# A change to a kernel

A Trainium2 kernel in raw Bass for eight cores. Each change is traced through the code before it is run; then its result is given, and at the end why.

## The inputs

From the reference program:

~~~python
kernel_name = 'mk_macaron_d1_jaxref_1024_c74e7c'
~~~

The reference program's inputs, by name, type and shape, before any split over the cores:

~~~text
L0_attn_x: float32 [8, 4096, 1024]
L0_attn_w: float32 [1024]
L0_attn_u: float32 [1024]
L0_attn_mix_k: float32 [1024]
L0_attn_mix_v: float32 [1024]
L0_attn_mix_r: float32 [1024]
L0_attn_Wk: float32 [1024, 1024]
L0_attn_Wv: float32 [1024, 1024]
L0_attn_Wr: float32 [1024, 1024]
L0_attn_Wo: float32 [1024, 1024]
L0_ffn_w_gate: float32 [4096, 1024]
L0_ffn_w_up: float32 [4096, 1024]
L0_ffn_w_down: float32 [1024, 4096]
~~~

## The kernel

This version passes the check below. Parts that the changes do not touch are left out, as marked.

~~~python
import contextlib
import numpy as np
import concourse.bass as bass
import concourse.mybir as mybir
from concourse.bass_utils import run_bass_kernel_spmd
F32 = mybir.dt.float32
BF16 = mybir.dt.bfloat16
F16 = mybir.dt.float16
F8 = mybir.dt.float8e4
ALU = mybir.AluOpType
ACT = mybir.ActivationFunctionType
AXX = mybir.AxisListType.X
P = 128
NEG = -1.0e30
RMAGIC = 12582912.0
HMAGIC = 1536.0
def _flat(t):
    return int(np.prod(t.shape[1:]))
def ap2(t, off, n, pcnt=P):
    return bass.AP(t, off, [[_flat(t), pcnt], [1, n]])
def ap3(t, off, d1, s1, d2, s2=1, pcnt=P):
    return bass.AP(t, off, [[_flat(t), pcnt], [s1, d1], [s2, d2]])
class Sig:
    def __init__(self, nc, ctx, name, table):
        self.sem = ctx.enter_context(nc.semaphore(name))
        self.n = 0
        self.whole = name in table
        self.at = table.setdefault(name, {})
    def tick(self, key=None, by=1):
        self.n += by
        if key is not None:
            self.at[key] = self.n
        return self.sem
    def val(self, key):
        return self.at[key] if self.whole else self.at.get(key, 1)
def build_pass(table, T, C, II):
    NCT = C // P
    TT = 512
    NSUB = TT // P
    NT = T // TT
    IW = 512
    NIW = II // IW
    NIC = II // P
    NST = NIW * NSUB
    ND = 8
    NJ = NIC // ND
    NW = 11
    NW0 = 5
    NFIRST = 3
    UB = 4096
    XW = TT + 16
    KD = 4
    NSLOT = NCT + 2
    SUM_BANK = (0, 1, 6)
    SLOT_FIRST = {0: 0, 1: 2, 2: 5, 3: 8, 4: 11, 5: 14, 6: 17, 7: 20, 8: 23, 9: 26}
    SLOT_LATER = {4: 0, 5: 5, 6: 10, 7: 15, 8: 20, 9: 24}
    nc = bass.Bass("TRN2", target_bir_lowering=False, dynamic_dma_scratch_size=1024)
    x_in = nc.dram_tensor("x", [T, C], F32, kind="ExternalInput").ap()
    out = nc.dram_tensor("out", [T, C], F32, kind="ExternalOutput").ap()
    wf_in = nc.dram_tensor("Wffn", [24, P, UB], F32, kind="ExternalInput").ap()
    wa_in = nc.dram_tensor("Watt", [16, P, UB // 2], F32, kind="ExternalInput").ap()
    prm_d = nc.dram_tensor("prm", [P, 5 * NCT], F32, kind="ExternalInput").ap()
    scr_f = nc.dram_tensor("scr_f", [24, P, UB], F8, kind="Internal").ap()
    scr_a = nc.dram_tensor("scr_a", [16, P, UB // 2], BF16, kind="Internal").ap()
    scr_x1 = nc.dram_tensor("scr_x1", [T, C], F32, kind="Internal").ap()
    scr_x2 = nc.dram_tensor("scr_x2", [T, C], F32, kind="Internal").ap()
    ctx = contextlib.ExitStack()
    with ctx:
        def sbt(name, shape, dt=F32):
            return ctx.enter_context(nc.sbuf_tensor(name, shape, dt))
        def sig(name):
            return Sig(nc, ctx, name, table)
        dv = sig("dve_done")
        ac = sig("act_done")
        pe = sig("pe_done")
        po = sig("pool_done")
        prm_in = sig("params_landed")
# ... lines 78 to 80 left out
        at_st = [sig(f"attn_chunk_stored{i}") for i in range(2)]
        w_in = [sig(f"unit_landed{i}") for i in range(NW)]
        x_ld = sig("x_landed")
        x_st = sig("x_stored")
# ... lines 85 to 87 left out
        psA = ctx.enter_context(nc.psum_tensor("psA", [P, 8, 512], F32))
        def psum(bank, n, pcnt=P):
            return ap2(psA, bank * 512, n, pcnt)
        prm = sbt("prm_sb", [P, 5 * NCT])
        wneg = sbt("wneg", [P, NCT])
# ... lines 93 to 114 left out
        dsc = [sbt(f"dsc{f}", [P, NSUB]) for f in range(2)]
        hm = sbt("hm", [P, NSUB, NIW // 2 + 1])
        ha = sbt("ha", [P, NSUB])
        wkd = sbt("wkd", [P, 1])
        prepd = sbt("prepd", [P, 1])
        hs = sbt("hs", [P, NSUB])
        xs = sbt("xs", [P, NSUB, C])
        xqT = sbt("xqT", [P, NCT, TT], F16)
        sctx = contextlib.ExitStack()
        def sb0(name, shape, dt=F32):
            return sctx.enter_context(nc.sbuf_tensor(name, shape, dt))
        atf = [sb0(f"atf{i}", [P, UB // 2]) for i in range(2)]
        atb = [sb0(f"atb{i}", [P, UB // 2], BF16) for i in range(2)]
        sctx.close()
        sctx = contextlib.ExitStack()
        atw = sb0("atw", [P, UB])
        junk = sb0("junk", [P, UB], F16)
        sctx.close()
        kvr_sb = [sbt(nm, [P, NCT, TT], F16) for nm in ("k_sb", "v_sb", "sr_sb")]
        k_sb, v_sb, sr_sb = kvr_sb
        sctx = contextlib.ExitStack()
        ring = [sb0(f"ring{i}", [P, UB // 2], BF16) for i in range(NW0)]
        gate = [sb0(f"gate{i}", [P, IW]) for i in range(4)]
        lctx = contextlib.ExitStack()
        cen0 = [lctx.enter_context(nc.sbuf_tensor(f"cen0{i}", [P, C], F32)) for i in range(NSUB)]
        xq0 = [lctx.enter_context(nc.sbuf_tensor(f"xq0{i}", [P, C], F16)) for i in range(NSUB)]
        lctx.close()
        hbuf = sb0("hbuf", [P, NSUB, II], F16)
        wctx = contextlib.ExitStack()
        def sb1(name, shape, dt=F32):
            return wctx.enter_context(nc.sbuf_tensor(name, shape, dt))
        wch = [ap2(sb1(f"wch{i}", [P, UB]), 0, UB) for i in range(6)] + [ap2(atw, 0, UB), ap2(xs, 0, UB)]
        qf = sb1("qf", [P, UB], F16)
        q8 = [sb1(f"q8{i}", [P, UB], F8) for i in range(2)]
        wctx.close()
        ring += [sb0(f"ring{i}", [P, UB // 2], BF16) for i in range(NW0, NW)]
        ring8 = [r.bitcast(F8) for r in ring]
        hqT = sb0("hqT", [P, NIC, TT], F16)
        xnT = sb0("xnT", [P, NCT, XW], BF16)
        lrp = [sb0(f"lrp{i}", [P, NCT, TT], BF16) for i in range(2)]
        rwk = lrp[1]
        wctx = contextlib.ExitStack()
        ob = sb1("ob", [P, TT + 1])
        pb = sb1("pb", [P, TT + 1])
        qb = sb1("qb", [P, TT + 1])
        bv = sb1("bv", [P, TT])
        eb = [sb1(f"eb{i}", [P, 3, TT]) for i in range(2)]
        dn = [sb1(f"dn{i}", [P, TT]) for i in range(2)]
        nm = [sb1(f"nm{i}", [P, TT]) for i in range(2)]
        wctx.close()
        wctx = contextlib.ExitStack()
        cen = [sb1(f"cen{i}", [P, C]) for i in range(NSUB)]
        xq = [sb1(f"xq{i}", [P, C], F16) for i in range(NSUB)]
        xn = [sb1(f"xn{i}", [P, C], BF16) for i in range(NSUB)]
        wctx.close()
        sctx.close()
        units = []
        for r in range(NT + 1):
            if r < NT:
                units += [("gu0", r, k) for k in range(2 * NIW)]
            if r >= 1:
                units += [("wo", r - 1, k) for k in range(4)]
            if r < NT:
                units += [("dn0", r, k) for k in range(ND)]
            if r >= 1:
                units += [("gu1", r - 1, k) for k in range(2 * NIW)]
            if r < NT:
                units += [("kvr", r, k) for k in range(12)]
            if r >= 1:
                units += [("dn1", r - 1, k) for k in range(ND)]
        unit_no = {u: n for n, u in enumerate(units)}
        N0 = 2 * NIW
        def slot(n):
            return n % NW0 if n < N0 else (5, 6, 7, 8, 9, 10, 1, 2, 3, 4, 0)[(n - N0) % NW]
        def before(n):
            if n < N0:
                return n - NW0
            return N0 - NW0 + n - N0 - (NW - NW0) if n < N0 + NW else n - NW
        def unit_src(ph, k):
            if ph in ("gu0", "gu1"):
                return scr_f[(k % 2) * 8 + k // 2, :, :]
            if ph in ("dn0", "dn1"):
                return scr_f[16 + k, :, :]
            if ph == "kvr":
                return scr_a[k, :, :]
            return scr_a[12 + k, :, :]
        def x_rows(t, i):
            return bass.AP(t.tensor, i * TT * C, [[C, P], [P * C, NSUB], [1, C]])
        def sync_prog(e):
            e.dma_start(prm[:], prm_d[:, :]).then_inc(prm_in.tick("all", 16), 16)
            e.dma_start(xs[:], x_rows(x_in, 0)).then_inc(x_ld.tick(("lnx", 0), 16), 16)
            def chunk(m):
                e.dma_start(wch[m % 8], wf_in[m, :, :]).then_inc(ch_in[m % 8].tick(m, 16), 16)
            def ternary_store(m):
                e.wait_ge(dv.sem, dv.val(("tern", m)))
                e.dma_start(scr_f[m, :, :], q8[m % 2][:]).then_inc(q8_st[m % 2].tick(m, 16), 16)
            def turn_xq(f, t, src=xq):
                for sub in range(NSUB):
                    e.wait_ge(dv.sem, dv.val(("xq", f, t, sub)))
                    e.dma_start_transpose(ap3(xqT, sub * P, NCT, TT, P), src[sub][:]
                                          ).then_inc(xqT_in[sub].tick((f, t), 16), 16)
            def turn_xn(t):
                for sub in range(NSUB):
                    e.wait_ge(dv.sem, dv.val(("xn", t, sub)))
                    e.dma_start_transpose(ap3(xnT, 16 + sub * P, NCT, XW, P), xn[sub][:]
                                          ).then_inc(xnT_in[sub].tick(t, 16), 16)
            def turn_hq(f, t, sub):
                e.wait_ge(dv.sem, dv.val(("hq", f, t, sub)))
                e.dma_start_transpose(ap3(hqT, sub * P, NIC, TT, P), ap2(hbuf, sub * II, II)
                                      ).then_inc(hqT_in[sub].tick((f, t), 16), 16)
            def after(ph, t, k):
                if ph in ("gu0", "gu1"):
                    f = int(ph == "gu1")
                    if k == 2 * NIW - 3:
                        turn_hq(f, t, 0)
                    if k == 2 * NIW - 2:
                        turn_hq(f, t, 1)
                    if k == 2 * NIW - 1:
                        turn_hq(f, t, 2)
                        turn_hq(f, t, 3)
                if ph == "dn0" and t >= 1 and k == 4:
                    turn_xq(1, t - 1)
                if ph == "wo" and t == NT - 1 and k == 3:
                    turn_xq(1, t)
                if ph == "gu0" and t == 0 and k == 15:
                    e.dma_start(xs[:], x_rows(x_in, 0)).then_inc(x_ld.tick(("d1", 0), 16), 16)
                if ph == "dn0" and t == 0 and k == ND - 1:
                    turn_xn(0)
                if ph == "gu1" and t + 1 < NT and k == 3:
                    turn_xn(t + 1)
                if ph == "kvr" and t + 1 < NT and k == 11:
                    turn_xq(0, t + 1)
                if ph == "gu0" and k == 1 and t >= 2:
                    e.wait_ge(dv.sem, dv.val(("dev", 1, t - 2, NSUB - 1)))
                    e.dma_start(x_rows(out, t - 2), xs[:]).then_inc(x_st.tick(("out", t - 2), 16), 16)
                if ph == "gu0" and k == 6 and t >= 1:
                    if t >= 2:
                        e.wait_ge(x_st.sem, x_st.val(("out", t - 2)))
                    else:
                        e.wait_ge(dv.sem, dv.val(("xread", 0, t)))
                    e.dma_start(xs[:], x_rows(scr_x1, t - 1)).then_inc(x_ld.tick(("wo", t - 1), 16), 16)
                if ph == "dn0" and k == 1 and t >= 1:
                    e.wait_ge(dv.sem, dv.val(("x2", t - 1, NSUB - 1)))
                    e.dma_start(x_rows(scr_x2, t - 1), xs[:]).then_inc(x_st.tick(("x2", t - 1), 16), 16)
                if ph == "dn0" and k == 5 and t >= 1:
                    e.wait_ge(dv.sem, dv.val(("xread", 1, t - 1)))
                    e.wait_ge(x_st.sem, x_st.val(("x2", t - 1)))
                    e.dma_start(xs[:], x_rows(x_in, t)).then_inc(x_ld.tick(("d1", t), 16), 16)
                r = t + 1 if ph == "gu1" else t
                if r < NT and ((ph == "gu1" and k == 1) or (ph == "kvr" and r == 0 and k == 0)):
                    e.wait_ge(dv.sem, dv.val(("dev", 0, r, NSUB - 1)))
                    e.dma_start(x_rows(scr_x1, r), xs[:]).then_inc(x_st.tick(("x1", r), 16), 16)
                if r + 1 < NT and ((ph == "gu1" and k == 10) or (ph == "kvr" and r == 0 and k == 3)):
                    e.wait_ge(dv.sem, dv.val(("xn", r, NSUB - 1)))
                    e.wait_ge(x_st.sem, x_st.val(("x1", r)))
                    e.dma_start(xs[:], x_rows(x_in, r + 1)).then_inc(x_ld.tick(("lnx", r + 1), 16), 16)
                if ph == "dn1" and t < NT - 1 and k == 1:
                    if t + 2 < NT:
                        e.wait_ge(dv.sem, dv.val(("xread", 0, t + 2)))
                    else:
                        e.wait_ge(dv.sem, dv.val(("xn", t + 1, NSUB - 1)))
                        e.wait_ge(x_st.sem, x_st.val(("x1", t + 1)))
                    e.wait_ge(x_st.sem, x_st.val(("x2", t)))
                    e.dma_start(xs[:], x_rows(scr_x2, t)).then_inc(x_ld.tick(("d2", t), 16), 16)
                if ph == "dn1" and t == NT - 2 and k == ND - 1:
                    e.wait_ge(dv.sem, dv.val(("dev", 1, t, NSUB - 1)))
                    e.dma_start(x_rows(out, t), xs[:]).then_inc(x_st.tick(("out", t), 16), 16)
                    e.wait_ge(x_st.sem, x_st.val(("out", t)))
                    e.dma_start(xs[:], x_rows(scr_x1, t + 1)).then_inc(x_ld.tick(("wo", t + 1), 16), 16)
            used_up = [0]
            def unit_load(n):
                ph, t, k = units[n]
                if before(n) >= 0:
                    e.wait_ge(pe.sem, pe.val(("unit", before(n))))
                    while used_up[0] <= before(n):
                        used_up[0] += 1
                        after(*units[used_up[0] - 1])
                if t == 0 and ph in ("gu0", "dn0"):
                    m = (k % 2) * 8 + k // 2 if ph == "gu0" else 16 + k
                    e.wait_ge(q8_st[m % 2].sem, q8_st[m % 2].val(m))
                if ph in ("kvr", "wo") and t == 0:
                    a = k + (12 if ph == "wo" else 0)
                    e.wait_ge(at_st[a % 2].sem, at_st[a % 2].val(a))
                dst = ring[slot(n)] if ph in ("kvr", "wo") else ring8[slot(n)]
                e.dma_start(dst[:], unit_src(ph, k)).then_inc(w_in[slot(n)].tick(n, 16), 16)
            for m in range(7):
                chunk(m)
            e.wait_ge(dv.sem, dv.val(("xread", 0, 0)))
            chunk(7)
            for m in range(16):
                if m < 8:
                    e.wait_ge(dv.sem, dv.val(("t1", m)))
                    chunk(m + 8)
                ternary_store(m)
                if m == 0:
                    turn_xq(0, 0, xq0)
                if 9 <= m <= 11:
                    unit_load(2 * (m - 9))
                    if m < 11:
                        unit_load(2 * (m - 9) + 1)
            for n in range(NW0, N0):
                unit_load(n)
                if n >= 11:
                    ternary_store(n + 5)
            for m in range(21, 24):
                ternary_store(m)
            e.wait_ge(dv.sem, dv.val("prep"))
            for n in range(N0, len(units)):
                unit_load(n)
            for n in range(len(units) - NW, len(units)):
                e.wait_ge(pe.sem, pe.val(("unit", n)))
                after(*units[n])
            e.wait_ge(dv.sem, dv.val(("dev", 1, NT - 1, NSUB - 1)))
            e.dma_start(x_rows(out, NT - 1), xs[:]).then_inc(x_st.tick(("out", NT - 1), 16), 16)
            e.wait_ge(x_st.sem, x_st.val(("out", NT - 1)))
        def gpsimd_prog(e):
            def own():
                e.wait_ge(po.sem, po.n)
            e.memset(mhalf[:], -0.5).then_inc(po.tick(), 1)
            def root(key):
                e.wait_ge(dv.sem, dv.val(("var", key)))
                var = ap3(mv, 1, NSUB, 2, 1)
                e.tensor_scalar(ve[:], var, 1.0e-5, None, ALU.add).then_inc(po.tick(), 1)
                own()
                e.tensor_tensor(ry[:], ve[:], mhalf[:], ALU.pow).then_inc(po.tick(), 1)
                own()
                e.tensor_tensor(rt[:], ry[:], ry[:], ALU.mult).then_inc(po.tick(), 1)
                own()
                e.tensor_tensor(rt[:], rt[:], ve[:], ALU.mult).then_inc(po.tick(), 1)
                own()
                e.tensor_scalar(rt[:], rt[:], -0.5, 1.5, ALU.mult, ALU.add).then_inc(po.tick(), 1)
                own()
                e.tensor_tensor(rstd[:], ry[:], rt[:], ALU.mult).then_inc(po.tick(("rstd", key)), 1)
            def cast(a):
                e.wait_ge(at_in[a % 2].sem, at_in[a % 2].val(a))
                if a >= 2:
                    e.wait_ge(at_st[a % 2].sem, at_st[a % 2].val(a - 2))
                e.tensor_copy(atb[a % 2][:], atf[a % 2][:]).then_inc(po.tick(("cast", a)), 1)
# ... lines 353 to 362 left out
        def scalar_prog(e):
            def own():
                e.wait_ge(ac.sem, ac.n)
            e.wait_ge(prm_in.sem, prm_in.val("all"))
            e.activation(wneg[:], ap2(prm, 0, NCT), ACT.Exp).then_inc(ac.tick("wexp"), 1)
            def abs_sum(m):
                e.wait_ge(ch_in[m % 8].sem, ch_in[m % 8].val(m))
                own()
                e.activation(junk[:], wch[m % 8], ACT.Abs, accum_out=red[:, m:m + 1]
                             ).then_inc(ac.tick(("abs", m)), 1)
            def scaled(m):
                if m % 8 == 0:
                    e.wait_ge(dv.sem, dv.val(("winv", m // 8)))
                if m % 2 and m < 16:
                    e.wait_ge(dv.sem, dv.val(("abs", m)))
                own()
                e.activation(wch[m % 8], wch[m % 8], ACT.Identity, bias=magic[:],
                             scale=winv[:, m // 8:m // 8 + 1]).then_inc(ac.tick(("scaled", m)), 1)
            for nb in range(0, 8, 2):
                abs_sum(nb)
            for m in range(8):
                scaled(m)
                if m in (2, 4, 6):
                    abs_sum(m + 6)
            abs_sum(14)
            def down_chunk(m):
                e.wait_ge(dv.sem, dv.val(("t1", m - 8)))
                e.dma_start(wch[m % 8], wf_in[m, :, :]).then_inc(ch_in[m % 8].tick(m, 16), 16)
            for m in range(8, 11):
                scaled(m)
            down_chunk(16)
            def prep_side(n):
                if n < 7:
                    down_chunk(17 + n)
                if n < 5:
                    scaled(11 + n)
                elif n < 19 and (n - 5) % 2 == 0:
                    abs_sum(16 + (n - 5) // 2)
                elif n == 18:
                    abs_sum(23)
                elif 20 <= n < 28:
                    scaled(16 + n - 20)
            def cast_load(a):
                if a >= 2:
                    e.wait_ge(po.sem, po.val(("cast", a - 2)))
                e.dma_start(atf[a % 2][:], wa_in[a, :, :]).then_inc(at_in[a % 2].tick(a, 16), 16)
            def cast_store(a):
                e.wait_ge(po.sem, po.val(("cast", a)))
                e.dma_start(scr_a[a, :, :], atb[a % 2][:]).then_inc(at_st[a % 2].tick(a, 16), 16)
            gate_free = [0] * 4
            def wkv_slot(t, i):
                if i < NCT:
                    b = i % 2
                    e.wait_ge(dv.sem, dv.val(("A", t, i)))
                    e.activation(ap2(eb[b], 0, 2 * TT), ap2(eb[b], 0, 2 * TT), ACT.Exp
                                 ).then_inc(ac.tick(), 1)
                if 1 <= i <= NCT:
                    b = (i - 1) % 2
                    e.wait_ge(dv.sem, dv.val(("B", t, i - 1)))
                    e.activation(dn[b][:], dn[b][:], ACT.Ln, bias=ones[:, 0:1]).then_inc(ac.tick(), 1)
                    own()
                    e.activation(dn[b][:], dn[b][:], ACT.Exp, scale=-1.0
                                 ).then_inc(ac.tick(("rec", t, i - 1)), 1)
                if i < NCT:
                    b = i % 2
                    e.activation(ap2(eb[b], 2 * TT, TT), ap2(eb[b], 2 * TT, TT), ACT.Sigmoid
                                 ).then_inc(ac.tick(("ex", t, i)), 1)
            def gu(f, t, side=None):
                for n in range(NST):
                    iw, sub = n // NSUB, n % NSUB
                    e.wait_ge(pe.sem, pe.val(("g", f, t, n)))
                    if gate_free[n % 4]:
                        e.wait_ge(dv.sem, gate_free[n % 4])
                    e.activation(gate[n % 4][:], psum(2 * (n % 4), IW), ACT.Silu,
                                 scale=gsc[f][:, sub:sub + 1]).then_inc(ac.tick(("gate", f, t, n)), 1)
                    gate_free[n % 4] = dv.val(("h", f, t, n))
                    if side is not None:
                        side(n)
            for r in range(NT + 1):
                s0 = KD if r >= 2 else 0
                starts = SLOT_LATER if r >= 2 else SLOT_FIRST
                def wkv_side(n):
                    for i in range(s0, NCT + 1):
                        if starts[i + 1] == n:
                            wkv_slot(r - 1, i)
                if r < NT:
                    gu(0, r, wkv_side if r >= 1 else prep_side)
                else:
                    for i in range(s0, NCT + 1):
                        wkv_slot(r - 1, i)
                if r >= 1:
                    gu(1, r - 1)
                if r == 0:
                    cast_load(0)
                    cast_load(1)
                    for a in range(16):
                        cast_store(a)
                        if a + 2 < 16:
                            cast_load(a + 2)
                    for i in range(2):
                        e.wait_ge(at_st[i].sem, at_st[i].val(14 + i))
                if r < NT:
                    for m in range(3):
                        for dch in range(NCT):
                            e.wait_ge(pe.sem, pe.val(("kvr", r, m, dch)))
                            e.activation(ap2(kvr_sb[m], dch * TT, TT), psum((m * NCT + dch) % 8, TT),
                                         ACT.Sigmoid if m == 2 else ACT.Copy
                                         ).then_inc(ac.tick(("kvr", r, m, dch)), 1)
                if 1 <= r < NT:
                    for i in range(KD):
                        wkv_slot(r, i)
        def vector_prog(e):
            def own():
                e.wait_ge(dv.sem, dv.n)
            e.memset(ones[:], 1.0).then_inc(dv.tick("ones"), 1)
            e.memset(magic[:], RMAGIC).then_inc(dv.tick(), 1)
            e.memset(stO[:], NEG).then_inc(dv.tick(), 1)
            e.memset(stP[:], 0.0).then_inc(dv.tick(), 1)
            e.memset(stQ[:], 0.0).then_inc(dv.tick(), 1)
            e.wait_ge(ac.sem, ac.val("wexp"))
            e.tensor_scalar(wneg[:], wneg[:], -1.0, None, ALU.mult).then_inc(dv.tick(), 1)
            def abs_sum(m):
                e.wait_ge(ch_in[m % 8].sem, ch_in[m % 8].val(m))
                e.tensor_reduce(red[:, m:m + 1], wch[m % 8], AXX, ALU.add,
                                apply_absolute_value=True).then_inc(dv.tick(("abs", m)), 1)
            def weight_mean(oi):
                e.wait_ge(ac.sem, ac.val(("abs", 8 * oi + (7 if oi == 2 else 6))))
                own()
                e.tensor_reduce(acc[:, oi:oi + 1], red[:, 8 * oi:8 * oi + 8], AXX, ALU.add
                                ).then_inc(dv.tick(("acc", oi)), 1)
                e.wait_ge(pe.sem, pe.val(("sum", oi)))
                e.tensor_scalar(wmean[:, oi:oi + 1], psum(SUM_BANK[oi], 1), 1.0 / (C * II), 1.0e-5,
                                ALU.mult, ALU.max).then_inc(dv.tick(("summed", oi)), 1)
                own()
                e.reciprocal(winv[:, oi:oi + 1], wmean[:, oi:oi + 1]).then_inc(dv.tick(("winv", oi)), 1)
                if oi < 2:
                    e.tensor_scalar(wk127[:, oi:oi + 1], wmean[:, oi:oi + 1], 1.0 / 127.0, None,
                                    ALU.mult).then_inc(dv.tick(), 1)
                else:
                    e.tensor_scalar(wkd[:], wmean[:, 2:3], 0.5, None, ALU.mult).then_inc(dv.tick(), 1)
            def ternary(m):
                b = m % 2
                own()
                e.wait_ge(ac.sem, ac.val(("scaled", m)))
                e.tensor_scalar(qf[:], wch[m % 8], RMAGIC, 1.0, ALU.subtract, ALU.min
                                ).then_inc(dv.tick(("t1", m)), 1)
                own()
                if m >= 2:
                    e.wait_ge(q8_st[b].sem, q8_st[b].val(m - 2))
                e.tensor_scalar(q8[b][:], qf[:], -1.0, None, ALU.max, saturate=False
                                ).then_inc(dv.tick(("tern", m)), 1)
            def prep_rest():
                for m in range(10, 16):
                    ternary(m)
                    yield
                for _ in range(12):
                    yield
                weight_mean(2)
                yield
                for m in range(16, 24):
                    ternary(m)
                    yield
                for i in range(2):
                    e.wait_ge(q8_st[i].sem, q8_st[i].val(22 + i))
                e.memset(prepd[:], 0.0).then_inc(dv.tick("prep"), 1)
            def stats(key):
                for sub in range(NSUB):
                    for j in range(2):
                        e.bn_stats(st6[:, sub, 6 * j:6 * j + 6], ap2(xs, sub * C + 512 * j, 512)
                                   ).then_inc(dv.tick(), 1)
                    yield
                own()
                for sub in range(NSUB):
                    e.bn_aggr(mv[:, sub, :], ap3(st6, sub * 12, 2, 6, 6)
                              ).then_inc(dv.tick(("var", key)), 1)
                yield
            def ln_quant(f, t, cen=cen, xq=xq):
                for _ in stats(("q", f, t)):
                    pass
                own()
                for sub in range(NSUB):
                    e.tensor_scalar(cen[sub][:], ap2(xs, sub * C, C), mv[:, sub, 0:1], None,
                                    ALU.subtract).then_inc(dv.tick(("xread", f, t)), 1)
                own()
                for sub in range(NSUB):
                    e.tensor_reduce(amax[:, sub:sub + 1], cen[sub][:], AXX, ALU.max,
                                    apply_absolute_value=True).then_inc(dv.tick(), 1)
                own()
                e.wait_ge(po.sem, po.val(("rstd", ("q", f, t))))
                e.tensor_tensor(amax[:], amax[:], rstd[:], ALU.mult).then_inc(dv.tick(), 1)
# ... lines 553 to 587 left out
            def ln_attn(t):
                r_now[0] = t
                own()
                if t:
                    e.tensor_copy(ap3(xnT, 15, NCT, XW, 1), ap3(xnT, 15 + TT, NCT, XW, 1)
                                  ).then_inc(dv.tick(), 1)
                else:
                    e.memset(ap3(xnT, 15, NCT, XW, 1), 0.0).then_inc(dv.tick(), 1)
                yield from stats(("n", t))
# ... lines 597 to 657 left out
            def wkv_C(t, ct):
                b = ct % 2
                own()
                e.wait_ge(ac.sem, ac.val(("rec", t, ct)))
                e.tensor_tensor(nm[b][:], nm[b][:], dn[b][:], ALU.mult).then_inc(dv.tick(), 1)
                own()
                e.tensor_tensor(ap2(rwk, ct * TT, TT), nm[b][:], ap2(sr_sb, ct * TT, TT), ALU.mult
                                ).then_inc(dv.tick(("rwk", t)), 1)
                yield
            def wkv_begin(t):
                e.wait_ge(ac.sem, ac.val(("kvr", t, 2, NCT - 1)))
                if t + 1 < NT:
                    for sub in range(NSUB):
                        e.wait_ge(xqT_in[sub].sem, xqT_in[sub].val((0, t + 1)))
                own()
            def wkv_slot(t, i):
                if i == 0:
                    wkv_begin(t)
                if i < NCT:
                    yield from wkv_A(t, i)
                if 1 <= i <= NCT:
                    yield from wkv_B(t, i - 1)
                if i >= 2:
                    yield from wkv_C(t, i - 2)
            def wkv(t, i0, i1):
                for i in range(i0, i1):
                    yield from wkv_slot(t, i)
            def wkv_paced(t, starts, pace):
                step = 0
                for i, at in starts.items():
                    while step < at:
                        yield
                        step += 1
                    k = 0
                    for _ in wkv_slot(t, i):
                        k += 1
                        if k % pace == 0:
                            yield
                            step += 1
# ... lines 697 to 712 left out
            def gu(f, t, bg, pace):
                for n in range(NST):
                    iw, sub = n // NSUB, n % NSUB
                    if iw == 0 and turned_before:
                        e.wait_ge(hqT_in[sub].sem, hqT_in[sub].val(turned_before[-1]))
                    e.wait_ge(pe.sem, pe.val(("u", f, t, n)))
                    e.wait_ge(ac.sem, ac.val(("gate", f, t, n)))
                    e.scalar_tensor_tensor(ap2(hbuf, sub * II + iw * IW, IW), psum(2 * (n % 4) + 1, IW),
                                           usc[f][:, sub:sub + 1], gate[n % 4][:], ALU.mult, ALU.mult
                                           ).then_inc(dv.tick(("h", f, t, n)), 1)
                    if iw % 2 and iw < NIW - 1:
                        own()
                        e.tensor_reduce(hm[:, sub, iw // 2:iw // 2 + 1],
                                        ap2(hbuf, sub * II + (iw - 1) * IW, 2 * IW), AXX, ALU.max,
                                        apply_absolute_value=True).then_inc(dv.tick(), 1)
                    if iw >= NIW - 2:
                        own()
                        c = NIW // 2 - 1 + iw - (NIW - 2)
                        e.tensor_reduce(hm[:, sub, c:c + 1], ap2(hbuf, sub * II + iw * IW, IW), AXX,
                                        ALU.max, apply_absolute_value=True).then_inc(dv.tick(), 1)
                    if iw == NIW - 1:
                        quant_h(f, t, sub)
                    for _ in range(pace):
                        next(bg, None)
                turned_before.append((f, t))
                for _ in bg:
                    pass
            turned_before = []
            def down_out(f, t):
                for sub in range(NSUB):
                    e.wait_ge(pe.sem, pe.val(("dn", f, t, sub)))
                    e.scalar_tensor_tensor(ap2(xs, sub * C, C), psum(2 * sub, C), dsc[f][:, sub:sub + 1],
                                           ap2(xs, sub * C, C), ALU.mult, ALU.add
                                           ).then_inc(dv.tick(("dev", f, t, sub)), 1)
            e.wait_ge(x_ld.sem, x_ld.val(("lnx", 0)))
            ln_quant(0, 0, cen0, xq0)
            for nb in range(1, 8, 2):
                abs_sum(nb)
            weight_mean(0)
            for m in range(8):
                ternary(m)
                if m in (3, 5, 7):
                    abs_sum(m + 6)
            abs_sum(15)
            weight_mean(1)
            own()
            e.tensor_scalar(gsc[0][:], amax[:], wk127[:, 0:1], None, ALU.mult).then_inc(dv.tick("gsc0"), 1)
            e.tensor_scalar(usc[0][:], amax[:], wk127[:, 1:2], None, ALU.mult).then_inc(dv.tick(), 1)
            for m in range(8, 10):
                ternary(m)
            for sub in range(NSUB):
                e.wait_ge(xqT_in[sub].sem, xqT_in[sub].val((0, 0)))
            for r in range(NT + 1):
                s0 = KD if r >= 2 else 0
                if r < NT:
                    gu(0, r, prep_rest() if r == 0 else wkv_paced(r - 1, SLOT_FIRST, 3) if r == 1
                       else wkv_paced(r - 1, SLOT_LATER, 2), 1)
                else:
                    for _ in wkv(r - 1, s0, NSLOT):
                        pass
                if r >= 1:
                    e.wait_ge(x_ld.sem, x_ld.val(("wo", r - 1)))
                    for sub in range(NSUB):
                        e.wait_ge(pe.sem, pe.val(("wo", r - 1, sub)))
                        e.tensor_tensor(ap2(xs, sub * C, C), psum(2 * sub, C), ap2(xs, sub * C, C), ALU.add
                                        ).then_inc(dv.tick(("x2", r - 1, sub)), 1)
# ... lines 779 to 784 left out
                if r >= 1:
                    gu(1, r - 1, ln_attn(r) if r < NT else iter(()), 3)
                elif r < NT:
                    for _ in ln_attn(r):
                        pass
                if r < NT:
                    e.wait_ge(pe.sem, pe.val(("kvr", r, 0, NCT - 1)))
                    for _ in lerp(2, lrp[0]):
                        pass
# ... lines 794 to 802 left out
        def tensor_prog(e):
            e.wait_ge(dv.sem, dv.val("ones"))
            def weight_sum(oi):
                e.wait_ge(dv.sem, dv.val(("acc", oi)))
                e.matmul(psum(SUM_BANK[oi], 1), ones[:], acc[:, oi:oi + 1], start=True, stop=True
                         ).then_inc(pe.tick(("sum", oi)), 1)
            weight_sum(0)
            weight_sum(1)
# ... lines 811 to 813 left out
            def bank(b):
                if dv_out[b]:
                    e.wait_ge(dv.sem, dv_out[b])
                if ac_out[b]:
                    e.wait_ge(ac.sem, ac_out[b])
                dv_out[b] = ac_out[b] = 0
                return b
            def landed(u):
                n = unit_no[u]
                e.wait_ge(w_in[slot(n)].sem, w_in[slot(n)].val(n))
                return slot(n)
            def used(u):
                pe.at[("unit", unit_no[u])] = pe.n
            def gu(f, t):
                ph = f"gu{f}"
                for iw in range(NIW):
                    for sub in range(NSUB):
                        n = iw * NSUB + sub
                        b = 2 * (n % 4)
                        if iw == 0:
                            e.wait_ge(xqT_in[sub].sem, xqT_in[sub].val((f, t)))
                        for j, nm_ in ((0, "g"), (1, "u")):
                            s = landed((ph, t, 2 * iw + j)) if sub == 0 else slot(unit_no[(ph, t, 2 * iw + j)])
                            bank(b + j)
                            for ct in range(NCT):
                                mm = e.matmul(psum(b + j, IW), ap2(xqT, ct * TT + sub * P, P),
                                              bass.AP(ring8[s], ct * IW, [[UB, P], [1, IW]]),
                                              start=(ct == 0), stop=(ct == NCT - 1))
                            mm.then_inc(pe.tick((nm_, f, t, n)), 1)
                            if sub == NSUB - 1:
                                used((ph, t, 2 * iw + j))
                        ac_out[b] = ac.val(("gate", f, t, n))
                        dv_out[b + 1] = dv.val(("h", f, t, n))
                        if f == 0 and t == 0 and n == 18:
                            bank(6)
                            weight_sum(2)
                            dv_out[6] = dv.val(("summed", 2))
            def down(f, t):
                ph = f"dn{f}"
                def block(k, sub):
                    s = slot(unit_no[(ph, t, k)])
                    for j in range(NJ):
                        for cw in range(2):
                            mm = e.matmul(psum(2 * sub + cw, 512),
                                          ap2(hqT, (k * NJ + j) * TT + sub * P, P),
                                          bass.AP(ring8[s], j * C + cw * 512, [[UB, P], [1, 512]]),
                                          start=(k == 0 and j == 0), stop=(k == ND - 1 and j == NJ - 1))
                    mm.then_inc(pe.tick(("dn", f, t, sub)), 1)
                    if sub == NSUB - 1:
                        used((ph, t, k))
                for sub in range(NSUB):
                    e.wait_ge(hqT_in[sub].sem, hqT_in[sub].val((f, t)))
                    bank(2 * sub)
                    bank(2 * sub + 1)
                    for k in range(NFIRST):
                        if sub == 0:
                            landed((ph, t, k))
                        block(k, sub)
                for k in range(NFIRST, ND):
                    landed((ph, t, k))
                    for sub in range(NSUB):
                        block(k, sub)
                for sub in range(NSUB):
                    dv_out[2 * sub] = dv_out[2 * sub + 1] = dv.val(("dev", f, t, sub))
            def kvr(t):
                for m in range(3):
                    e.wait_ge(dv.sem, dv.val(("lerp", m, t)))
                    for k in range(4):
                        s = landed(("kvr", t, m * 4 + k))
                        for j in range(2):
                            dch = k * 2 + j
                            b = bank((m * NCT + dch) % 8)
                            for ct in range(NCT):
                                mm = e.matmul(psum(b, TT), ap2(ring[s], (j * NCT + ct) * P, P),
                                              ap2(lrp[m % 2], ct * TT, TT),
                                              start=(ct == 0), stop=(ct == NCT - 1))
                            mm.then_inc(pe.tick(("kvr", t, m, dch)), 1)
                            ac_out[b] = ac.val(("kvr", t, m, dch))
                        used(("kvr", t, m * 4 + k))
            def wo(t):
                e.wait_ge(dv.sem, dv.val(("rwk", t)))
                for k in range(4):
                    s = landed(("wo", t, k))
                    for sub in range(NSUB):
# ... lines 898 to 900 left out
                        for j in range(2):
                            for cw in range(2):
                                mm = e.matmul(psum(2 * sub + cw, 512),
                                              ap2(rwk, (k * 2 + j) * TT + sub * P, P),
                                              ap2(ring[s], j * C + cw * 512, 512),
                                              start=(k == 0 and j == 0), stop=(k == 3 and j == 1))
                        mm.then_inc(pe.tick(("wo", t, sub)), 1)
                    used(("wo", t, k))
                for sub in range(NSUB):
# ... lines 910 to 923 left out
        with nc.Block() as block:
# ... lines 925 to 928 left out
            block.tensor(tensor_prog)
    return nc
def build_nc(T=4096, C=1024, II=4096):
    table = {}
    build_pass(table, T, C, II)
    return build_pass(table, T, C, II)
def kernel(L0_attn_x, L0_attn_w, L0_attn_u, L0_attn_mix_k, L0_attn_mix_v,
           L0_attn_mix_r, L0_attn_Wk, L0_attn_Wv, L0_attn_Wr, L0_attn_Wo,
           L0_ffn_w_gate, L0_ffn_w_up, L0_ffn_w_down):
    x = np.ascontiguousarray(np.asarray(L0_attn_x, dtype=np.float32))
    B, T, C = x.shape
    II = int(L0_ffn_w_gate.shape[0])
    def rows_units(w):
        w = np.asarray(w, np.float32).reshape(8, 512, 8, 128)
        return w.transpose(0, 3, 2, 1).reshape(8, 128, 4096)
    def cols_units(w, n):
        w = np.asarray(w, np.float32).reshape(C, n, -1, 128)
        return w.transpose(1, 3, 2, 0).reshape(n, 128, -1)
    def proj_units(w):
        w = np.asarray(w, np.float32).reshape(4, 2, 128, 8, 128)
        return w.transpose(0, 4, 1, 3, 2).reshape(4, 128, 2048)
    prm = np.stack([np.asarray(p, np.float32).reshape(C // 128, 128).T
                    for p in (L0_attn_w, L0_attn_u, L0_attn_mix_k, L0_attn_mix_v, L0_attn_mix_r)],
# ... lines 952 to 963 left out
    outp = np.stack([np.asarray(res.results[b]["out"], dtype=np.float32)
                     for b in range(B)], axis=0)
    return np.ascontiguousarray(outp)
~~~

## The check

Each version is built for the chip and then run in the instruction-level simulator with its race detector on. The run must end, and the outputs must be finite and agree with the reference within bounds. A version can fail by a data race, a semaphore race, a deadlock, NaN or inf, wrong values, a read of memory that it has not written, or a refusal by the build. The simulator fills memory that was never written with NaN and refuses most reads of bytes that still belong to an earlier tile.

## Change 1, to the kernel above

~~~diff
--- before.py
+++ after.py
@@ -147,9 +147,9 @@
         qf = sb1("qf", [P, UB], F16)
         q8 = [sb1(f"q8{i}", [P, UB], F8) for i in range(2)]
         wctx.close()
+        hqT = sb0("hqT", [P, NIC, TT], F16)
         ring += [sb0(f"ring{i}", [P, UB // 2], BF16) for i in range(NW0, NW)]
         ring8 = [r.bitcast(F8) for r in ring]
-        hqT = sb0("hqT", [P, NIC, TT], F16)
         xnT = sb0("xnT", [P, NCT, XW], BF16)
         lrp = [sb0(f"lrp{i}", [P, NCT, TT], BF16) for i in range(2)]
         rwk = lrp[1]
@@ -183,9 +183,9 @@
             if r >= 1:
                 units += [("dn1", r - 1, k) for k in range(ND)]
         unit_no = {u: n for n, u in enumerate(units)}
-        N0 = 2 * NIW
+        N0 = 2 * NIW + ND
         def slot(n):
-            return n % NW0 if n < N0 else (5, 6, 7, 8, 9, 10, 1, 2, 3, 4, 0)[(n - N0) % NW]
+            return n % NW0 if n < N0 else (5, 6, 7, 8, 9, 10, 4, 0, 1, 2, 3)[(n - N0) % NW]
         def before(n):
             if n < N0:
                 return n - NW0
@@ -236,7 +236,8 @@
                     turn_xq(1, t - 1)
                 if ph == "wo" and t == NT - 1 and k == 3:
                     turn_xq(1, t)
-                if ph == "gu0" and t == 0 and k == 15:
+                if ph == "dn0" and t == 0 and k == 0:
+                    e.wait_ge(dv.sem, dv.val(("t1", 23)))
                     e.dma_start(xs[:], x_rows(x_in, 0)).then_inc(x_ld.tick(("d1", 0), 16), 16)
                 if ph == "dn0" and t == 0 and k == ND - 1:
                     turn_xn(0)
@@ -282,13 +283,15 @@
                     e.wait_ge(x_st.sem, x_st.val(("out", t)))
                     e.dma_start(xs[:], x_rows(scr_x1, t + 1)).then_inc(x_ld.tick(("wo", t + 1), 16), 16)
             used_up = [0]
+            def progress(n):
+                e.wait_ge(pe.sem, pe.val(("unit", n)))
+                while used_up[0] <= n:
+                    used_up[0] += 1
+                    after(*units[used_up[0] - 1])
             def unit_load(n):
                 ph, t, k = units[n]
                 if before(n) >= 0:
-                    e.wait_ge(pe.sem, pe.val(("unit", before(n))))
-                    while used_up[0] <= before(n):
-                        used_up[0] += 1
-                        after(*units[used_up[0] - 1])
+                    progress(before(n))
                 if t == 0 and ph in ("gu0", "dn0"):
                     m = (k % 2) * 8 + k // 2 if ph == "gu0" else 16 + k
                     e.wait_ge(q8_st[m % 2].sem, q8_st[m % 2].val(m))
@@ -312,12 +315,16 @@
                     unit_load(2 * (m - 9))
                     if m < 11:
                         unit_load(2 * (m - 9) + 1)
-            for n in range(NW0, N0):
+            for n in range(NW0, 2 * NIW):
                 unit_load(n)
-                if n >= 11:
-                    ternary_store(n + 5)
-            for m in range(21, 24):
-                ternary_store(m)
+            for k in range(ND):
+                ternary_store(16 + k)
+                if k == 1:
+                    unit_load(2 * NIW)
+                    unit_load(2 * NIW + 1)
+                    progress(2 * NIW - 1)
+                if k >= 2:
+                    unit_load(2 * NIW + k)
             e.wait_ge(dv.sem, dv.val("prep"))
             for n in range(N0, len(units)):
                 unit_load(n)
@@ -396,12 +403,14 @@
                     down_chunk(17 + n)
                 if n < 5:
                     scaled(11 + n)
-                elif n < 19 and (n - 5) % 2 == 0:
-                    abs_sum(16 + (n - 5) // 2)
-                elif n == 18:
-                    abs_sum(23)
-                elif 20 <= n < 28:
-                    scaled(16 + n - 20)
+                if n in (8, 10, 13, 15, 18, 20, 23, 25):
+                    abs_sum(16 + (8, 10, 13, 15, 18, 20, 23, 25).index(n))
+                if n == 27:
+                    scaled(16)
+                    scaled(17)
+                if n == NST - 1:
+                    for m in range(18, 24):
+                        scaled(m)
             def cast_load(a):
                 if a >= 2:
                     e.wait_ge(po.sem, po.val(("cast", a - 2)))
@@ -515,13 +524,16 @@
                 for m in range(10, 16):
                     ternary(m)
                     yield
-                for _ in range(12):
+                for _ in range(20):
                     yield
                 weight_mean(2)
                 yield
-                for m in range(16, 24):
+                ternary(16)
+                ternary(17)
+                for _ in range(5):
+                    yield
+                for m in range(18, 24):
                     ternary(m)
-                    yield
                 for i in range(2):
                     e.wait_ge(q8_st[i].sem, q8_st[i].val(22 + i))
                 e.memset(prepd[:], 0.0).then_inc(dv.tick("prep"), 1)
@@ -844,7 +856,7 @@
                                 used((ph, t, 2 * iw + j))
                         ac_out[b] = ac.val(("gate", f, t, n))
                         dv_out[b + 1] = dv.val(("h", f, t, n))
-                        if f == 0 and t == 0 and n == 18:
+                        if f == 0 and t == 0 and n == 26:
                             bank(6)
                             weight_sum(2)
                             dv_out[6] = dv.val(("summed", 2))
~~~

### Trace

**Step 1. The hunks in order.**
- Allocation: `hqT` (32 KiB per partition) moves ahead of `ring5..10` (4 KiB each). Both overlay the closed region of `wch0..5`, `qf`, `q8`.
- `N0` goes from 16 to 24, and the tail of the slot list becomes `4, 0, 1, 2, 3`.
- The `("d1", 0)` load of `xs` moves from gu0 unit k=15 to dn0 unit k=0, with a wait on `("t1", 23)`.
- `progress` is split out of `unit_load`.
- Sync interleaves stores 16..23 with loads of units 16..23.
- ACT: `abs_sum(16..23)` goes to n=8..25, `scaled(16)`, `scaled(17)` to n=27, and `scaled(18..23)` to n=31.
- DVE `prep_rest`: `weight_mean(2)` comes later, `ternary(16)`, `ternary(17)` run together, and `ternary(18..23)` come last.
- PE: `weight_sum(2)` moves from n=18 to n=26, in bank 6.

**Step 2. Space and the moved hqT.** From the end of `hbuf`, the overlay is `wch0..5` at 0..96 KiB, `qf` at 96..104, and `q8` at 104..112. `hqT` now lies at 0..32 KiB, on `wch0` and `wch1`. `ring5..10` lie at 32..56 KiB, on `wch2` and half of `wch3`. `xnT` still starts at 56 KiB, so the total is unchanged. The last chunks in `wch0` and `wch1` are 16 and 17.

**Step 3. Is hqT written while chunks 16 and 17 are still read?** The DVE background takes one `next` per n. `ternary(10..15)` fall at n=0..5, the 20 yields at n=6..25, `weight_mean(2)` at n=26, and `ternary(16)`, `ternary(17)` at n=27. `quant_h` for sub 0 is at n=28. `turn_hq` waits for `dv.val(("hq", f, t, sub))`, a later count of the same DVE semaphore than both t1 ticks. That wait closes it.

**Step 4. Slots.** For n<24 the slot is n%5 and before is n-5. Units 24..29 take slots 5..10. Unit 30 takes slot 4, with before = 19+30-24-6 = 19, and 19%5=4. Unit 31 takes slot 0 with before 20, and unit 34 takes slot 3 with before 23. From 35 on, before is n-11, with period 11. All tenants match. Slots 5..10 are first filled after `dv.val("prep")`, which follows every ternary. Closed.

**Step 5. Does the new sync order deadlock?**
- Store 16 waits for tern 16 (DVE, n=27). Units 5..15 needed only units 0..10 used, so gu0 can reach there.
- After store 17, units 16 and 17 load (before 11 and 12), and `progress(15)` waits for the end of gu0 and issues the four `turn_hq`.
- Units 18, 19, 20 need 13, 14, 15. Unit 21 needs unit 16 used, which needs units 16..18 landed; these are already issued.
- `after(dn0, 0, 0)` then waits for t1 23. That needs tern 22, hence q8 store 20, issued at k=4. t1 23 precedes the wait on store 21, which is also already issued.
- Stores 22 and 23 follow, and then `prep`.

No cycle appears. The moved `xs` load is ordered behind the reading of chunk 23, since `wch[7]` is `xs`.

**Step 6. weight_mean(2) against PE and ACT.** `abs_sum(23)` is at ACT n=25, before gate 26. DVE at n=26 ticks `acc` and waits for `("sum", 2)`. PE issues it after its n=26 matmuls (banks 4, 5), and `bank(6)` first waits for gate 23. At n=27, `bank(6)` waits for `("summed", 2)`. `scaled(16)` at n=27 waits for `winv` 2, which DVE produces in its n=26 background without needing gate 27. No loop and no bank conflict here.

**Step 7. Where does chunk 22 live, and who writes those bytes next?** `wch[6]` is `atw`. The first `sctx` holds `atf0`, `atf1` (8 KiB each) and `atb0`, `atb1`. It closes, and the second `sctx` puts `atw` (16 KiB) and `junk` at the same base. So `atf0` is the first half of `atw` and `atf1` the second half.

The last reader of chunk 22 is `e.tensor_scalar(qf[:], wch[m % 8], RMAGIC, ...)` in `ternary(22)`, on DVE. The next writer is `e.dma_start(atf[a % 2][:], wa_in[a, :, :])` in `cast_load(0)` and `cast_load(1)`, issued from ACT right after `gu(0, 0, prep_side)`.

**Step 8. What orders these two?** `cast_load` waits only `if a >= 2`. Before the change, order came from the gate wait: at n=31 ACT does `e.wait_ge(dv.sem, gate_free[n % 4])`, the tick of h(27). The old background ran `weight_mean(2)` at n=18 and `ternary(16..23)` at n=19..26, so t1 22 (n=25) lay below h(27).

Now the background spends its remaining yields at n=27..31. `ternary(18..23)` run only in `for _ in bg: pass`, after h(31). The wait on h(27) therefore no longer covers t1 22.

**Step 9. Any other wait on ACT in between?** After gate 31, `side(31)` runs `scaled(18..23)`. `scaled` waits for `winv` when `m % 8 == 0`, for DVE's abs when `m % 2 and m < 16`, and otherwise only for ACT's own count in `own()`. None applies to DVE for 18..23. `r >= 1` is false at r=0, so `cast_load(0)` and `cast_load(1)` follow at once. The own wait before `scaled(23)` orders ACT's write of chunk 22 ahead of the DMA, but not DVE's read.

**Step 10. Is the overlap real in time?** DVE's t1 22 needs scaled 22. It also stands behind t1 and tern of 18..21, whose stores sync must issue, with sync held at `progress(15)` and `turn_hq`. ACT can issue the DMAs as soon as `scaled(23)` is dispatched; the Trainium skill says engines run in parallel and are ordered only through semaphores. So the DMA write to `atf0`/`atf1` and the DVE read of `atw` are unordered, and the DMA can overwrite chunk 22 before it is quantized.

**Step 11. Remaining places.** `junk` (over `atb`) is last written at n=25 by ACT, and `cast(0)` follows an ACT-issued load. The bodies of `quant_h`, `ln_attn` and part of `gpsimd_prog` are partly left out; no printed line there adds a wait to ACT's `cast_load`.

**Step 12. Forecast.** Slots, the moved `hqT` and the sync order hold. The fault is the lost ordering between `ternary(22)` and `cast_load(0)`/`cast_load(1)` on the same SBUF bytes. It is missing on every schedule. Wrong weights could follow from it, but the race detector should report the unordered pair first.

Verdict before the run: it fails with a data race (chance of passing: 5 in 100).

### Result

The version read memory that it had not written, or went out of bounds.

~~~text
RuntimeError: Attempt to read data for sbuf tensor atw (id: 45) accessed memory that's potentially conflicting with
  - atf0 (line 125, 
~~~

## Trying a fix

Steps 7 to 9 found this fault: the message's atw holds chunk 22, still read by `ternary(22)`, while its atf0 is the target of `cast_load(0)`, which has no DVE wait. The message is cut after "line 125,". One wait before both loads covers atf1 too.

~~~diff
--- before.py
+++ after.py
@@ -463,4 +463,5 @@
                     gu(1, r - 1)
                 if r == 0:
+                    e.wait_ge(dv.sem, dv.val(("t1", 22)))
                     cast_load(0)
                     cast_load(1)
~~~

The wait puts both loads after DVE's last read of atw, and through `scaled(22)` after ACT's write. It closes no cycle: `scaled(18..23)` are already issued, tern 20 and 21 need only stores 18 and 19, and Sync reaches those without any cast. Space is unchanged. The remaining risk is a second fault hidden by this one, around the moved hqT, the xs load or a left-out line. Chance of passing: 88 in 100.

The patched version passed the check.

The run confirms that one DVE wait closes the refusal, and that no second fault shows in the check; the patched version was not run on a chip. The patch cures the fault and adds no order beyond need, as chunk 22 fills both load targets. It holds the first two `wa_in` loads back only until t1 22; the second half of `ternary(22)` and all of `ternary(23)` may still run beside them. The same wait inside `cast_load` for `a < 2` would serve too.

## Why change 1 failed

The deciding rule is the check's own: most reads of bytes that by then belong to another tensor are refused, and this one was. In the passing kernel no wait in `cast_load` protected the read; ACT's gate wait at n=31 did, because t1 22 came before h(27) in DVE's order. A chip could be harmed too: the Trainium skill's overview says engines are ordered only through semaphores, so `wa_in` data can replace chunk 22 before it is quantized.

The trace in hindsight. Steps 7 to 9 hold and decide the case. Step 12 went wrong in "the race detector should report the unordered pair first." It assumed, without checking, which check meets the pair first.

Step 7 had already shown two tensors on the same bytes, and step 10 had the DMA able to run ahead of the DVE read. With the write first and under another tensor's name, the ownership refusal was the result to forecast.

Step 10 also overstates what holds that read, in "t1 and tern of 18..21, whose stores sync must issue". T1 22 follows tern 21, which waits for store 19, so of the stores of 18 to 21 only 18 and 19 must come first. The patched version's wait rests on this: sync reaches store 19 without any cast, so no cycle closes.

To carry over. When background work is moved past the last wait that another engine makes on it, check what that engine, or a DMA that it issues, writes next over the same bytes. If that write carries another tensor's name and lands before the read in the simulated run, the ownership refusal on the late read can come before a race report, as it did here.
